# A change to a kernel

A Trainium2 kernel in raw Bass. Each change is traced through the code before it is run; then its result is given, and at the end why.

## The inputs

From the reference program:

~~~python
kernel_name = 'mk_lm_tower_d1_tok_ids1024_r4_ae537c'
~~~

The reference program's inputs, by name, type and shape:

~~~text
x: int32 [2, 2048]
L0_tok_emb_table: float32 [64, 179]
L0_tok_proj_w: float32 [77, 2112]
L0_tok_proj_b: float32 [77]
L0_tok_window: float32 [64]
L0_attn_Wq: float32 [256, 256]
L0_attn_bq: float32 [256]
L0_attn_Wk: float32 [256, 256]
L0_attn_bk: float32 [256]
L0_attn_Wv: float32 [256, 256]
L0_attn_bv: float32 [256]
L0_ffn_router_w: float32 [256, 8]
L0_ffn_router_b: float32 [8]
L0_ffn_w1: float32 [8, 256, 512]
L0_ffn_b1: float32 [8, 512]
L0_ffn_w2: float32 [8, 512, 256]
L0_ffn_b2: float32 [8, 256]
~~~

## The kernel

This version passes the check below. Parts that the changes do not touch are left out, as marked.

~~~python
from contextlib import ExitStack
import numpy as np
import concourse.bass as bass
from concourse import mybir
ALU = mybir.AluOpType
ACT = mybir.ActivationFunctionType
AX = mybir.AxisListType
F32 = mybir.dt.float32
F16 = mybir.dt.float16
BF16 = mybir.dt.bfloat16
I32 = mybir.dt.int32
P = 128
B, L = 2, 2048
TOK = B * L
V, NF, FR = 64, 33, 33
H, DE = 256, 179
DS = H - DE
NFP = 17
KZ = V + FR + 1
GRP, NG = 512, TOK // 512
NT = TOK // P
TPG = GRP // P
WCTX = 2
WIN = GRP + 2 * WCTX
KEYS = P + 2 * WCTX
EVEN = KZ - 2
HW = WIN // 2
OW = H + 8 + 1
E, FF = 8, 512
CAP = 1280
ST = CAP // P
UNIT = 2 * P
UPE = CAP // UNIT
NU = E * UPE
POS = (2 * TOK + E * (UNIT - 1)) // UNIT
BOTH = ((2 * TOK + E * (P - 1)) // P) // 2
SMALL = POS - BOTH
EARLY = 7
EARLY_CHUNKS = 2
RY = 8
AHEAD = 7
BATCH = 4
FT = FF // P
STAGES = 10
EXTRA = 384
KEX = 2 * WCTX
XB = 8
GB = 4
RING = 16
ROW = H + 16
META = E + 1
FAR = 32768.0
CHUNKS = ((0, 2), (2, 2), (4, 2), (6, 2))
EPS = 1e-5
SEGS = 4
SEG = WIN // SEGS
SEG_ROWS = NG // 2 * SEGS
LOW_ON_DVE = (0, 1, 2, 11, 12, 13, 14, 15)
BY_PRODUCT = 2
TINY = 1e-30
FLOOR = -88.0
SEED, SEED_A, SEED_B = 0x5F1FFFF9, 0.703952253, 2.38924456
R_GAIN = 0.375 * SEED_A
DFT_SCALE = 256.0
X_SCALE = 16.0
W_SCALE = 256.0
FRAMES_PER_BANK = 512 // (2 * NFP)
C_DFT = 0
C_IOTA = C_DFT + 4 * NFP
C_PART = C_IOTA + P
C_ID = C_PART + 1
C_TRI = C_ID + P
C_SUM = C_TRI + P
C_ROW97 = C_SUM + 2 * SEG_ROWS - 1
C_TOK = C_ROW97 + KZ
C_PREF = C_TOK + NT
C_BASE = C_PREF + E
C_LIM = C_BASE + E
C_DUMP = C_LIM + E
C_PAD = C_DUMP + 2 * NT
C_BLOCK = C_PAD + ST
C_FULL = C_BLOCK + TPG
C_MORE = C_FULL + NU
C_SOME = C_MORE + NU
C_ROW = C_SOME + NU
C_EXPERT = C_ROW + 1
C_INSIDE = C_EXPERT + 1
NCONST = C_INSIDE + 1
def wait(eng, sem, value):
    if isinstance(value, int) and value <= 0:
        return
    eng.wait_ge(sem, value)
def build(nc, ids_frames, ids_win, window, emb, proj_w, proj_b, wq, wk, wv, bqk, bv, wr, br,
          w1, b1, w2, b2, consts, frames_of, masks, out):
    with ExitStack() as ctx:
        def sb(name, shape, dt=F32):
            return ctx.enter_context(nc.sbuf_tensor(name, shape, dt))
        def sem(name):
            return ctx.enter_context(nc.semaphore(name))
# ... lines 100 to 105 left out
        before = sb("before", [P, E])
# ... lines 107 to 124 left out
        def carve(region, at, parts, dims, dt=F32, first=0):
            size = {F32: 4, I32: 4, F16: 2, BF16: 2}[dt]
            n = int(np.prod(dims))
            words = (n * size + 3) // 4
            ap = region[first:first + parts, at:at + words]
            if dt != F32:
                ap = ap.bitcast(dt)
            if len(dims) > 1:
                names = [f"d{i}" for i in range(len(dims))]
                ap = ap.rearrange(f"p ({' '.join(names)}) -> p {' '.join(names)}",
                                  **{m: d for m, d in zip(names[1:], dims[1:])})
            return ap
# ... lines 137 to 159 left out
        stage += stage[:2 * E - STAGES]
        mask = carve(reg_a, 0, P, [4, TPG, KEYS])
        used = 4 * TPG * KEYS
        def work(parts, dims, dt=F32):
            nonlocal used
            ap = carve(reg_a, used, parts, dims, dt)
            used += (int(np.prod(dims)) * (2 if dt in (F16, BF16) else 4) + 3) // 4
            return ap
        u = work(KZ, [2, WIN])
        gT = work(KZ, [GRP])
        sm = work(P, [TPG, KEYS])
        pr = work(P, [TPG, KEYS])
        zm = carve(reg_a, used - TPG * KEYS, KZ, [2, HW])
        prT = work(P, [GRP])
        prE = work(TPG * KEX, [TPG, 32])
        zm_odd = carve(reg_a, used, KZ, [2, HW])
        ut = work(P, [TPG, KZ])
        utE = work(TPG * KEX, [KZ])
        yT = work(KZ, [GRP])
        inv_std = work(KZ, [2, WIN])
        sd = work(SEG_ROWS, [SEG])
        rinv = work(SEG_ROWS, [SEG])
        nmx = work(P, [TPG])
        psum_row = work(P, [TPG])
        prec = work(P, [TPG])
        warm = work(P, [2])
        uE = work(KZ, [2, TPG * KEX])
        prX = work(P, [TPG * KEX])
        assert used <= 8960
        qT = carve(reg_a, 4 * TPG * KEYS + 2 * WIN, P, [2, B, KZ])
        kT = carve(reg_a, 4 * TPG * KEYS + 2 * WIN + GRP + 2 * TPG * KEYS, P, [2, B, KZ])
        projT = carve(reg_a, 4 * TPG * KEYS + 2 * WIN + 2 * B * KZ, DS, [B * FR])
        cut = 0
        def route(dims, dt=F32):
            nonlocal cut
            ap = carve(reg_r, cut, P, dims, dt)
            cut += int(np.prod(dims))
            return ap
        lg, ex, c1, p2, c2, far, cell = (route([8, E]) for _ in range(7))
        oh = route([2, 8, E])
        both = route([2, 8, E])
        picked, ordered = route([2, 8]), route([2, 8])
        vm, k1, m2_, k2, half = (route([8]) for _ in range(5))
        newly = route([E])
        assert cut <= 896
        stats = sb("stats", [P, NT, 6])
        gap, var2, half_v, seed = (sb(n, [P, NT]) for n in ("gap", "var2", "half_v", "seed"))
        wq_s = carve(reg_p, 0, P, [2, H])
        wk_s = carve(reg_p, 512, P, [2, H])
        wv_s = carve(reg_p, 1024, P, [2, H])
        wr_s = sb("wr_s", [P, 2, E])
        ta = sb("ta", [KZ, B, OW])
        tb = sb("tb", [KZ, B, OW])
        tcT = sb("tcT", [P, 2, B, KZ])
        tvT = sb("tvT", [P, 2, B, KZ])
        ball = sb("ball", [KZ, B, KZ])
        mall = sb("mall", [KZ, B, KZ])
        tmean = sb("tmean", [KZ, 4, B])
        bqk_s = sb("bqk_s", [P, 2, 2])
        br_s = sb("br_s", [P, E])
        win_s = sb("win_s", [P, 1])
        ids_f = carve(reg_h, 7722, P, [B * FR], I32)
        wd = carve(reg_h, 7788, P, [2, 2 * NFP])
        wd_hi = carve(reg_h, 7856, P, [2, 2 * NFP], F16)
        wd16 = carve(reg_h, 7890, P, [2, 2 * NFP], F16)
        bv_s = carve(reg_h, 8192, 1, [H])
        pb_col = carve(reg_h, 8448, DS, [1])
        epsr = sb("epsr", [P, 1])
        tiny = sb("tiny", [P, 1])
        r16 = sb("r16", [P, NT])
        hout = carve(reg_p, 0, P, [2, TPG, H])
        b2s = carve(reg_w, 0, P, [E, H])
        bank = [ctx.enter_context(nc.psum_tensor(f"bank{i}", [P, 512], F32)) for i in range(8)]
        bank_s = [bank[0], bank[1]]
        at_ = 2 * KEYS + 8 * E
        ranks = bank[1][:, 2 * KEYS:at_]
        totals = bank[1][0:NU, at_:at_ + E]
        flags = bank[1][0:NU, at_ + E:at_ + E + NU]
        listed = bank[1][0:1, at_ + E + NU:at_ + E + 4 * NU]
        assert at_ + E + 4 * NU <= 512
        slot_rows = nc.dram_tensor("slot_rows", [E * CAP + 2 * TOK, ROW], F32, kind="Internal").ap()
        slot_x = slot_rows.bitcast(F16)
        inv_dram = nc.dram_tensor("inv_rows", [NG, WIN], F32, kind="Internal").ap()
        ld_con_first = sem("ld_con_first")
        ld_con, ld_ids, ld_emb, ld_pw = sem("ld_con"), sem("ld_ids"), sem("ld_emb"), sem("ld_pw")
        ld_proj, ld_zc, ld_mask = sem("ld_proj"), sem("ld_zc"), sem("ld_mask")
        ld_win, ld_bias = sem("ld_win"), sem("ld_bias")
        ld_stage = [sem(f"ld_stage{k}") for k in range(STAGES)]
        ld_b2 = sem("ld_b2")
        wd_chain, wd_ready, oh_ready = sem("wd_chain"), sem("wd_ready"), sem("oh_ready")
        dft_done, sq_done, m2_done, root_done, mag_done = (sem(n) for n in (
            "dft_done", "sq_done", "m2_done", "root_done", "mag_done"))
        enc_biased, enc_turned = sem("enc_biased"), sem("enc_turned")
        enc_done, t_zero, t_chain, ta_centred = sem("enc_done"), sem("t_zero"), sem("t_chain"), sem("ta_centred")
        tcT_done, tcT_ready = sem("tcT_done"), sem("tcT_ready")
        m_done, m_ready, q_done, k_done, qk_copied, qk_ready = (sem(n) for n in (
            "m_done", "m_ready", "q_done", "k_done", "qk_copied", "qk_ready"))
        v_done, v_chain, tb_centred, b_done, b_ready = (sem(n) for n in (
            "v_done", "v_chain", "tb_centred", "b_done", "b_ready"))
        tvT_done, tvT_ready, lr_done, tabs_ready = (sem(n) for n in (
            "tvT_done", "tvT_ready", "lr_done", "tabs_ready"))
        z_ready, mz_done, zm_ready, zm_used, sd_ready, rinv_ready, inv_landed, one_landed = (sem(n) for n in (
            "z_ready", "mz_done", "zm_ready", "zm_used", "sd_ready", "rinv_ready", "inv_landed", "one_landed"))
        u_ready, g_done, g_ready, s_done, masked = (sem(n) for n in (
            "u_ready", "g_done", "g_ready", "s_done", "masked"))
        spread_done, u_half = sem("spread_done"), sem("u_half")
        exp_done, rec_ready, probs_ready, ut_done, ut_ready, pt_done = (sem(n) for n in (
            "exp_done", "rec_ready", "probs_ready", "ut_done", "ut_ready", "pt_done"))
        prT_ready, mix_done, mix_ready, o_done, hc_ready = (sem(n) for n in (
            "prT_ready", "mix_done", "mix_ready", "o_done", "hc_ready"))
        stats_ready, prE_ready, uE_ready = sem("stats_ready"), sem("prE_ready"), sem("uE_ready")
        hout_ready, scaled, pair_hi, stage_free, stage_free_v = (sem(n) for n in (
            "hout_ready", "scaled", "pair_hi", "stage_free", "stage_free_v"))
        var_chain, r_ready, x_hi, x_lo, rows_sent, fill_ready, filled = (sem(n) for n in (
            "var_chain", "r_ready", "x_hi", "x_lo", "rows_sent", "fill_ready", "filled"))
        rt_chain, second_ready, half_ready, counts_ready, ranks_done, ranks_read, slots_ready = (sem(n) for n in (
            "rt_chain", "second_ready", "half_ready", "counts_ready", "ranks_done", "ranks_read", "slots_ready"))
        l1_done, gelu_done, hi_ready, lo_ready = (sem(n) for n in (
            "l1_done", "gelu_done", "hi_ready", "lo_ready"))
        y_done, y_scaled, y_ready, b2_ready, misc_ready = (sem(n) for n in (
            "y_done", "y_scaled", "y_ready", "b2_ready", "misc_ready"))
        sent_low = [sem(f"sent_low{c}") for c in range(len(CHUNKS))]
        sent_high = [sem(f"sent_high{c}") for c in range(len(CHUNKS))]
        landed = [sem(f"landed{j}") for j in range(XB)]
        meta_landed = [sem(f"meta_landed{j}") for j in range(XB)]
        scattered, run_open = sem("scattered"), sem("run_open")
        ahead_ready, ahead_counted = sem("ahead_ready"), sem("ahead_counted")
        before_ready, totals_done, totals_read, order_ready, listed_done, table_ready = (sem(n) for n in (
            "before_ready", "totals_done", "totals_read", "order_ready", "listed_done", "table_ready"))
        hout_sent = [sem(f"hout_sent{j}") for j in range(2)]
        iota_f = con[:, C_IOTA:C_IOTA + P]
        part_f = con[:, C_PART:C_PART + 1]
        ident = con[:, C_ID:C_ID + P]
        def chunk_tiles(c):
            first, n = CHUNKS[c]
            return range(TPG * first, TPG * (first + n))
        def ended(g):
            return [c for c, (first, n) in enumerate(CHUNKS) if first + n - 1 == g]
        def chunk_of(n):
            return next(c for c in range(len(CHUNKS)) if n in chunk_tiles(c))
        def tiles_of(p):
            return 1 if EARLY <= p < EARLY + SMALL else 2
        def rows_of(p):
            return P * tiles_of(p)
        def tile_number(p, s):
            return 2 * p + s - min(max(p - EARLY, 0), SMALL)
        def tiles_after(p, j):
            s = {1: 0, FT - 1: 1}.get(j, 2)
            tiles = [(p - 1, s)] if p and s < tiles_of(p - 1) else []
            return tiles + [(p, 0), (p, 1)] if (p, j) == (POS - 1, FT - 1) else tiles
        units = con[0:NU, C_IOTA:C_IOTA + NU]
        def unit_values(engine, column, first):
            turn, last = (0, EARLY) if first < EARLY else (1, min(first + BATCH, POS))
            values = nc.values_load_multi_w_load_instructions(
                table[0:1, turn, column, first:last], engines=[engine],
                min_val=0, max_val=(UNIT * (NU - 1), E - 1)[column],
                skip_runtime_bounds_check_because="the table holds places of a sort of NU units and constants")[1]
            return {first + n: value for n, value in enumerate(values)}
        def new_values(p):
            return p == 0 or (p >= EARLY and (p - EARLY) % BATCH == 0)
        w1_v = w1.rearrange("e (k p) f -> p e k f", p=P)
        w2_v = w2.rearrange("e (k p) f -> p e k f", p=P)
        def load_stage(eng, n):
            src, k = ((w1_v, 2), (w2_v, FT))[n % 2]
            eng.dma_start(stage[n].rearrange("p (k c) -> p k c", k=k), src[:, n // 2, :, :]
                          ).then_inc(ld_stage[n % STAGES], 16)
        def pool_lows(n):
            return n - sum(m < n for m in LOW_ON_DVE)
        def wait_stage(eng, n):
            if n in LOW_ON_DVE:
                eng.wait_ge(stage_free_v, LOW_ON_DVE.index(n) + 1)
            else:
                eng.wait_ge(stage_free, pool_lows(n) + 1)
        def wait_weights(eng):
            eng.wait_ge(stage_free, pool_lows(2 * E))
            eng.wait_ge(stage_free_v, len(LOW_ON_DVE))
# ... lines 336 to 339 left out
        def _(sp):
            sp.dma_start(con[:, 0:C_PART], consts[:, 0:C_PART]).then_inc(ld_con_first, 16)
            sp.dma_start(win_s[:, :], window).then_inc(ld_con_first, 16)
            sp.dma_start(ids_f, ids_frames).then_inc(ld_ids, 16)
            for n in range(2):
# ... lines 345 to 349 left out
            sp.dma_start(pb_col, proj_b.rearrange("(p o) -> p o", o=1)).then_inc(ld_pw, 16)
            sp.wait_ge(t_zero, 1)
            for b in range(B):
                sp.dma_start(ta[0:V, b, 0:DE], emb).then_inc(ld_emb, 16)
# ... lines 354 to 371 left out
            for n in range(STAGES, 2 * E):
                wait_stage(sp, n - STAGES)
                load_stage(sp, n)
            def send_inverse(half):
                sp.wait_ge(rinv_ready, half + 1)
                sp.dma_start(inv_dram[half * (NG // 2):(half + 1) * (NG // 2), :].rearrange(
                    "g (s w) -> (g s) w", s=SEGS), rinv).then_inc(rows_sent, 16)
                sp.wait_ge(rows_sent, 16 * (half + 1))
            def spread_inverse(g):
                if g >= BY_PRODUCT + 2:
                    sp.wait_ge(u_ready, g - 1)
                wait(sp, inv_landed, 32 * (g - BY_PRODUCT))
                src = inv_dram[g:g + 1, :]
                sp.dma_start(inv_std[0:EVEN, g % 2, :], src.partition_broadcast(EVEN)).then_inc(inv_landed, 16)
                sp.dma_start(inv_std[EVEN:KZ - 1, g % 2, :], src).then_inc(inv_landed, 16)
            def send_residual(g):
                sp.wait_ge(hout_ready, (g + 1) * TPG)
                sp.dma_start(out[g * TPG:(g + 1) * TPG, :, :].rearrange("t p c -> p t c"),
                             hout[:, g % 2, :, :]).then_inc(hout_sent[g % 2], 16)
            def load_unit(p, ahead):
                if p < XB:
                    sp.wait_ge(o_done, TPG * (p + 1))
                wait(sp, l1_done, FT * (p - ahead + 1))
                b = p % XB
                wait(sp, meta_landed[b], 16 * (p // XB))
                sp.dma_start(meta[:, p, :, :],
                             slot_rows.bitcast(I32)[bass.ds(rows[p], UNIT), H:H + META].rearrange(
                                 "(s p) c -> p s c", p=P)).then_inc(meta_landed[b], 16)
                sp.dma_start_transpose(out=xT[b], in_=slot_x[bass.ds(rows[p], UNIT), 0:2 * H]
                                       ).then_inc(landed[b], 16)
            rows = {}
            def fill(first):
                sp.wait_ge(fill_ready, 2)
                for e in range(first, first + 2):
                    sp.dma_start(slot_rows[e * CAP:(e + 1) * CAP, :].rearrange("(p t) c -> p t c", p=P),
                                 x2w[:, 0:ST, :]).then_inc(filled, 16)
            send_inverse(0)
            spread_inverse(2)
            spread_inverse(3)
            fill(0)
            fill(2)
            send_inverse(1)
            fill(4)
            spread_inverse(4)
            fill(6)
            sp.dma_start(out[NT:NT + ST, :, :].rearrange("t p c -> (t p) c").rearrange(
                "(p t) c -> p t c", p=P), x2w[:, 0:ST, 0:H]).then_inc(filled, 16)
            spread_inverse(5)
            for g in range(NG):
                if g == 2:
                    wait_weights(sp)
                    sp.dma_start(b2s, b2.partition_broadcast(P)).then_inc(ld_b2, 16)
                if g == NG - 2:
                    for c in range(EARLY_CHUNKS):
                        sp.wait_ge(sent_low[c], 16 * len(chunk_tiles(c)))
                        sp.wait_ge(sent_high[c], 16 * len(chunk_tiles(c)))
                    sp.wait_ge(table_ready, 1)
                    rows.update(unit_values(mybir.EngineType.SP, 0, 0))
                    for p in range(3):
                        load_unit(p, 3)
                if g == NG - 1:
                    load_unit(3, 3)
                send_residual(g)
                if g + 6 < NG:
                    spread_inverse(g + 6)
            for p in range(4, EARLY):
                load_unit(p, 3)
            sp.wait_ge(table_ready, 2)
            for p in range(EARLY, POS):
                if new_values(p):
                    rows.update(unit_values(mybir.EngineType.SP, 0, p))
                if p == EARLY:
                    for c in range(EARLY_CHUNKS, len(CHUNKS)):
                        sp.wait_ge(sent_low[c], 16 * len(chunk_tiles(c)))
                        sp.wait_ge(sent_high[c], 16 * len(chunk_tiles(c)))
                load_unit(p, AHEAD)
            sp.wait_ge(scattered, 16 + 16 * tile_number(POS, 0))
        @block.gpsimd
        def _(pool):
            nc.gpsimd.dma_start(br_s[:, :], br.partition_broadcast(P)).then_inc(scattered, 16)
            nc.gpsimd.memset(ta[:, :, :], 0.0).then_inc(t_zero, 1)
            nc.gpsimd.memset(tb[:, :, :], 0.0).then_inc(t_zero, 1)
            nc.gpsimd.memset(sixteen[:, :], X_SCALE).then_inc(t_zero, 1)
            nc.gpsimd.memset(tiny[:, :], TINY / DFT_SCALE ** 2).then_inc(t_zero, 1)
            nc.gpsimd.memset(x2w, 0.0).then_inc(fill_ready, 1)
            def pair_low(n):
                dst = (w1s, w2s)[n % 2]
                pool.wait_ge(pair_hi, n + 1)
                nc.gpsimd.tensor_tensor(dst[:, 1, n // 2, :, :].rearrange("p k c -> p (k c)"), stage[n],
                                        dst[:, 0, n // 2, :, :].rearrange("p k c -> p (k c)"),
                                        ALU.subtract).then_inc(stage_free, 1)
            for n in range(2 * E):
                if n not in LOW_ON_DVE:
                    pair_low(n)
            pool.wait_ge(filled, 16 * (E + 1))
            def send_rows(c, side):
                pool.wait_ge(slots_ready, c + 1)
                for n in chunk_tiles(c):
                    pool.wait_ge(x_lo, n + 1)
                    nc.gpsimd.indirect_dma_start(
                        out=slot_rows,
                        out_offset=bass.IndirectOffsetOnAxis(ap=slots[:, side, n:n + 1], axis=0),
                        in_=x2w[:, n % RING, :], in_offset=None).then_inc((sent_low, sent_high)[side][c], 16)
            for c in range(len(CHUNKS)):
                send_rows(c, 0)
                send_rows(c, 1)
            for j in range(2):
                pool.wait_ge(hout_sent[j], 8 * NG)
            for p in range(POS):
                if p in (0, EARLY):
                    pool.wait_ge(table_ready, 1 if p < EARLY else 2)
                due_seen = pool.value_load(table[0:1, 0 if p < EARLY else 1, 2, p:p + 1], min_val=16,
                                           max_val=16 + 32 * POS)
                pool.wait_ge(scattered, due_seen)
                pool.sem_inc(run_open, 1)
                pool.wait_ge(meta_landed[p % XB], 16 * (p // XB + 1))
                for s in range(tiles_of(p)):
                    pool.wait_ge(y_ready, tile_number(p, s) + 1)
                    nc.gpsimd.indirect_dma_start(
                        out=out.rearrange("t p c -> (t p) c"),
                        out_offset=bass.IndirectOffsetOnAxis(ap=meta[:, p, s, 0:1], axis=0),
                        in_=y[:, p % RY, s, :], in_offset=None, compute_op=ALU.add).then_inc(scattered, 16)
        @block.scalar
        def _(act):
            act.wait_ge(t_zero, 4)
            nc.scalar.activation(warm[:, 0:1], sixteen[:, 0:1], ACT.Sqrt)
            def pair_high(n):
                act.wait_ge(ld_stage[n % STAGES], 16 * (n // STAGES + 1))
                if n >= 2 * E // 2 - 1:
                    act.wait_ge(z_ready, 2)
                if n in LOW_ON_DVE:
                    nc.scalar.activation((w1s, w2s)[n % 2][:, 0, n // 2, :, :].rearrange("p k c -> p (k c)"), stage[n],
                                         ACT.Copy, scale=W_SCALE).then_inc(pair_hi, 1)
                    return
                nc.scalar.activation(stage[n], stage[n], ACT.Copy, scale=W_SCALE).then_inc(scaled, 1)
                act.wait_ge(scaled, pool_lows(n) + 1)
                nc.scalar.activation((w1s, w2s)[n % 2][:, 0, n // 2, :, :].rearrange("p k c -> p (k c)"), stage[n],
                                     ACT.Copy).then_inc(pair_hi, 1)
            for c, (first, n) in enumerate(chunks):
                act.wait_ge(dft_done, c + 1)
                nc.scalar.activation(sq[:, first:first + n, :, :].rearrange("p f r j -> p (f r j)"),
                                     dft_bank[c][:, 0:n * 2 * NFP], ACT.Square).then_inc(sq_done, 1)
            for c, (first, n) in enumerate(chunks):
                act.wait_ge(m2_done, c + 1)
                nc.scalar.activation(root[:, first:first + n, :], m2[:, first:first + n, :], ACT.Sqrt,
                                     scale=1.0 / DFT_SCALE ** 2, bias=tiny[:, 0:1]).then_inc(root_done, 1)
            for n in range(2):
                pair_high(n)
            act.wait_ge(enc_done, 1)
            act.wait_ge(ld_pw, 32)
            nc.scalar.activation(projT, bank[1][0:DS, 0:B * FR], ACT.Identity, bias=pb_col).then_inc(enc_biased, 1)
            for n in range(2, 6):
                pair_high(n)
            def deviations(half):
                act.wait_ge(zm_used, NG // 2 * (half + 1))
                act.wait_ge(misc_ready, 5)
                wait(act, rinv_ready, half)
                nc.scalar.activation(sd, bank[2 + half][0:SEG_ROWS, 0:SEG], ACT.Sqrt, scale=1.0 / H,
                                     bias=epsr[0:SEG_ROWS, 0:1]).then_inc(sd_ready, 1)
            deviations(0)
            act.wait_ge(q_done, 1)
            nc.scalar.activation(qT[:, :, :, :].rearrange("p j b k -> p (j b k)"), bank[6][:, 0:2 * B * KZ],
                                 ACT.Copy).then_inc(qk_copied, 1)
            act.wait_ge(k_done, 1)
            nc.scalar.activation(kT[:, :, :, :].rearrange("p j b k -> p (j b k)"), bank[7][:, 0:2 * B * KZ],
                                 ACT.Copy).then_inc(qk_copied, 1)
            pair_high(6)
            act.wait_ge(b_done, 1)
            nc.scalar.activation(ball[:, :, :].rearrange("p b k -> p (b k)"), bank[4][0:KZ, 0:B * KZ],
                                 ACT.Copy, scale=-H ** -0.5).then_inc(b_ready, 1)
            pair_high(7)
            def copy_g(g):
                act.wait_ge(g_done, g + 1)
                wait(act, s_done, g)
                nc.scalar.activation(gT, bank[4][0:KZ, :], ACT.Copy).then_inc(g_ready, 1)
            def copy_ut(g):
                act.wait_ge(ut_done, g + 1)
                wait(act, mix_done, g)
                nc.scalar.activation(ut.rearrange("p t k -> p (t k)"), bank[5][:, 0:TPG * KZ],
                                     ACT.Copy).then_inc(ut_ready, 1)
                nc.scalar.activation(utE, bank[5][0:TPG * KEX, TPG * KZ:(TPG + 1) * KZ],
                                     ACT.Copy).then_inc(ut_ready, 1)
            def exps(g, t):
                if t == 0:
                    wait(act, pt_done, g)
                act.wait_ge(masked, TPG * g + t + 1)
                nc.scalar.activation(pr[:, t, :], sm[:, t, :], ACT.Exp, bias=nmx[:, t:t + 1], scale=-1.0,
                                     accum_out=psum_row[:, t:t + 1]).then_inc(exp_done, 1)
            def copy_prT(g):
                act.wait_ge(pt_done, g + 1)
                wait(act, mix_done, g)
                nc.scalar.activation(prT, bank[3][:, :], ACT.Copy).then_inc(prT_ready, 1)
            def rows_high(c, tiles):
                act.wait_ge(r_ready, c + 1)
                act.wait_ge(filled, 16 * (E + 1))
                for n in tiles:
                    if n >= RING:
                        old = chunk_of(n - RING)
                        act.wait_ge(sent_low[old], 16 * len(chunk_tiles(old)))
                        act.wait_ge(sent_high[old], 16 * len(chunk_tiles(old)))
                    nc.scalar.activation(x2[:, n % RING, 0:H], hc[:, n, 0:H], ACT.Copy,
                                         scale=r16[:, n:n + 1]).then_inc(x_hi, 1)
            def residual_rows(g, tiles=range(TPG)):
                wait(act, hout_sent[g % 2], 16 * (g // 2))
                for t in tiles:
                    n = TPG * g + t
                    act.wait_ge(hc_ready, n + 1)
                    nc.scalar.activation(hout[:, g % 2, t, :], hc[:, n, 0:H], ACT.Identity,
                                         bias=hc[:, n, OW - 1:OW]).then_inc(hout_ready, 1)
            def route_halves(c):
                n = len(chunk_tiles(c))
                act.wait_ge(second_ready, c + 1)
                nc.scalar.activation(half[:, 0:n], m2_[:, 0:n], ACT.Tanh, scale=-0.5).then_inc(half_ready, 1)
            def evict(g, t):
                n = TPG * g + t
                act.wait_ge(o_done, n + 1)
                nc.scalar.activation(hc[:, n, :], bank[6 + t % 2][:, 0:OW], ACT.Copy).then_inc(hc_ready, 1)
# ... lines 589 to 618 left out
                    copy_ut(g + 1)
                    for c in ended(g - 1):
                        rows_high(c, chunk_tiles(c)[1:3])
                    for c in ended(g - 2):
                        rows_high(c, chunk_tiles(c)[7:])
                    copy_prT(g + 1)
                if not more:
                    residual_rows(g - 1)
                if more2:
                    copy_g(g + 2)
                if more:
                    for c in ended(g - 1):
                        rows_high(c, chunk_tiles(c)[3:6])
                if g == 3:
                    act.wait_ge(ld_b2, 16)
                    nc.scalar.activation(b2s.rearrange("p e c -> p (e c)"), b2s.rearrange("p e c -> p (e c)"),
                                         ACT.Copy, scale=X_SCALE * W_SCALE).then_inc(b2_ready, 1)
                if g == NG - 2:
                    nc.scalar.activation(warm[:, 0:1], epsr[:, :], ACT.Gelu)
            def stages_of_rows(g):
                act.wait_ge(stage_free, pool_lows(2 * E))
                act.wait_ge(stage_free_v, LOW_ON_DVE.index(13 + g) + 1)
            copy_g(0)
            for n in range(8, 11):
                pair_high(n)
            deviations(1)
            nc.scalar.activation(warm[:, 1:2], epsr[:, :], ACT.Exp)
            for t in range(TPG):
                exps(0, t)
            copy_ut(0)
            pair_high(11)
            copy_prT(0)
            copy_g(1)
            pair_high(12)
            pair_high(13)
            for g in range(NG):
                attend(g)
            last = len(CHUNKS) - 1
            def gelu(p, j):
                n = FT * p + j
                act.wait_ge(l1_done, n + 1)
                wait(act, lo_ready, n - GB + 1)
                nc.scalar.activation(gel[:, n % GB, 0:rows_of(p)], bank[(0, 2, 3)[n % 3]][:, 0:rows_of(p)], ACT.Gelu,
                                     bias=b1s[:, bass.ds(expert[p], 1), j:j + 1].rearrange("p e f -> p (e f)"),
                                     scale=1.0 / (X_SCALE * W_SCALE)).then_inc(gelu_done, 1)
            def weighted(p, s):
                n = tile_number(p, s)
                if s == 0:
                    act.wait_ge(meta_landed[p % XB], 16 * (p // XB + 1))
                    if p >= RY:
                        act.wait_ge(run_open, p - RY + UPE + 1)
                act.wait_ge(y_done, n + 1)
                nc.scalar.activation(y[:, p % RY, s, :], bank[4 + n % 4][:, 0:H], ACT.Copy,
                                     scale=metaf[:, p, s, 1:META][:, bass.ds(expert[p], 1)]).then_inc(y_scaled, 1)
            act.wait_ge(ld_bias, 16)
            expert = {}
            for p in range(POS):
                if new_values(p):
                    act.wait_ge(table_ready, 1 if p < EARLY else 2)
                    expert.update(unit_values(mybir.EngineType.Activation, 1, p))
                for j in range(FT):
                    gelu(p, j)
                    if (p, j) == (0, 1):
                        rows_high(last, chunk_tiles(last)[0:2])
                    if (p, j) == (0, 3):
                        route_halves(last)
                    if (p, j) == (1, 0):
                        rows_high(last, chunk_tiles(last)[2:4])
                    if (p, j) == (1, 1):
                        rows_high(last, chunk_tiles(last)[4:6])
                    if (p, j) == (1, 2):
                        rows_high(last, chunk_tiles(last)[6:])
                    if (p, j) == (1, 3):
                        residual_rows(NG - 1)
                    for tile in tiles_after(p, j):
                        weighted(*tile)
        @block.vector
        def _(dve):
            chain = {}
            def then(ins, s):
                chain[id(s)] = chain.get(id(s), 0) + 1
                ins.then_inc(s, 1)
                dve.wait_ge(s, chain[id(s)])
            dve.wait_ge(ld_con_first, 32)
            wdf = wd.rearrange("p a b -> p (a b)")
            then(nc.vector.tensor_scalar(wdf, con[:, C_DFT:C_DFT + 4 * NFP], win_s[:, 0:1], DFT_SCALE,
                                         ALU.mult, ALU.mult), wd_chain)
            then(nc.vector.tensor_copy(wd_hi.rearrange("p a b -> p (a b)"), wdf), wd_chain)
            nc.vector.tensor_copy(wd16[0:V, :, :], wd_hi[0:V, :, :]).then_inc(wd_ready, 1)
            nc.vector.tensor_tensor(wd16[V:P, :, :], wd[V:P, :, :], wd_hi[V:P, :, :],
                                    ALU.subtract).then_inc(wd_ready, 1)
            dve.wait_ge(ld_ids, 16)
            for first, n in chunks:
                nc.vector.tensor_tensor(
                    onehot[:, first:first + n, :],
                    ids_f[:, first:first + n].unsqueeze(2).to_broadcast([P, n, V]),
                    con[:, C_IOTA:C_IOTA + V].unsqueeze(1).to_broadcast([P, n, V]),
                    ALU.is_equal).then_inc(oh_ready, 1)
            for c, (first, n) in enumerate(chunks):
                dve.wait_ge(sq_done, c + 1)
                nc.vector.tensor_tensor(m2[:, first:first + n, :], sq[:, first:first + n, 0, :],
                                        sq[:, first:first + n, 1, :], ALU.add).then_inc(m2_done, 1)
            for c, (first, n) in enumerate(chunks):
                dve.wait_ge(root_done, c + 1)
                nc.vector.scalar_tensor_tensor(mag[:, first:first + n, :], m2[:, first:first + n, :], 0.0,
                                               root[:, first:first + n, :], ALU.is_gt, ALU.mult).then_inc(mag_done, 1)
            dve.wait_ge(ld_win, 32)
            dve.wait_ge(ld_con, 16)
            for n in range(2):
                nc.vector.tensor_scalar(zall[0:V, n * (NG // 2):(n + 1) * (NG // 2), :].rearrange("p g w -> p (g w)"),
                                        ids[n], part_f[0:V, :], None, ALU.is_equal).then_inc(z_ready, 1)
            nc.vector.memset(epsr[:, :], EPS).then_inc(misc_ready, 1)
            nc.vector.tensor_copy(tri_b[:, :], con[:, C_TRI:C_TRI + P]).then_inc(misc_ready, 1)
            nc.vector.memset(ones_b[:, :], 1.0).then_inc(misc_ready, 1)
            nc.vector.tensor_copy(base_b[:, :], con[:, C_BASE:C_BASE + E]).then_inc(misc_ready, 1)
            nc.vector.memset(before[:, :], 0.0).then_inc(misc_ready, 1)
            dve.wait_ge(fill_ready, 1)
            nc.vector.tensor_copy(x2i[:, 0:ST, H], con[:, C_PAD:C_PAD + ST]).then_inc(fill_ready, 1)
            def pair_low(n):
                dst = (w1s, w2s)[n % 2]
                dve.wait_ge(pair_hi, n + 1)
                nc.vector.scalar_tensor_tensor(dst[:, 1, n // 2, :, :].rearrange("p k c -> p (k c)"), stage[n], W_SCALE,
                                               dst[:, 0, n // 2, :, :].rearrange("p k c -> p (k c)"),
                                               ALU.mult, ALU.subtract).then_inc(stage_free_v, 1)
            for n in range(2):
                pair_low(n)
            dve.wait_ge(ld_emb, 32)
            dve.wait_ge(t_zero, 4)
            dve.wait_ge(enc_turned, 1)
            then(nc.vector.tensor_copy(ta[V:V + FR, :, DE:H],
                                       bank[2][V:V + FR, 0:B * DS].rearrange("p (b d) -> p b d", b=B)), t_chain)
            def centre(tab_ap, src, m, chain_sem, done):
                then(nc.vector.tensor_reduce(tmean[:, m, :], src, AX.X, ALU.add), chain_sem)
                then(nc.vector.tensor_scalar(tmean[:, m + 1, :], tmean[:, m, :], 1.0 / H, None,
                                             ALU.mult), chain_sem)
                nc.vector.tensor_tensor(tab_ap[:, :, 0:H], src,
                                        tmean[:, m + 1, :].unsqueeze(2).to_broadcast([KZ, B, H]),
                                        ALU.subtract).then_inc(done, 1)
                nc.vector.tensor_copy(tab_ap[:, :, OW - 1], tmean[:, m + 1, :]).then_inc(done, 1)
            centre(ta, ta[:, :, 0:H], 0, t_chain, ta_centred)
            dve.wait_ge(tcT_done, 1)
            nc.vector.tensor_copy(tcT[:, :, :, :].rearrange("p k b z -> p (k b z)"),
                                  bank[4][:, 0:2 * B * KZ]).then_inc(tcT_ready, 1)
            dve.wait_ge(m_done, 1)
            nc.vector.tensor_copy(mall[:, :, :].rearrange("p b k -> p (b k)"), bank[5][0:KZ, 0:B * KZ]).then_inc(m_ready, 1)
            pair_low(2)
            dve.wait_ge(ld_zc, 32)
            def times_z(g):
                dve.wait_ge(mz_done, g + 1)
                if g >= 2:
                    dve.wait_ge(zm_used, g - 1)
                bk, to = ((0, zm), (6, zm_odd))[g % 2]
                for hf in range(2):
                    nc.vector.tensor_tensor(to[:, hf, :], bank[bk + hf][0:KZ, 0:HW],
                                            zall[:, g, hf * HW:(hf + 1) * HW], ALU.mult).then_inc(zm_ready, 1)
            def invert(half):
                dve.wait_ge(sd_ready, half + 1)
                wait(dve, rows_sent, 16 * half)
                wait(dve, spread_done, 2 * BY_PRODUCT * half)
                nc.vector.reciprocal(rinv, sd).then_inc(rinv_ready, 1)
            for g in range(4):
                times_z(g)
            invert(0)
            dve.wait_ge(qk_copied, 2)
            dve.wait_ge(ld_proj, 16 * 6)
            for n, dst in enumerate((qT, kT)):
                nc.vector.tensor_copy(dst[:, :, :, KZ - 1],
                                      bqk_s[:, n, :].unsqueeze(2).to_broadcast([P, 2, B])).then_inc(qk_ready, 1)
            def firsts(tokens):
                return tokens[:, KEX:WIN].rearrange("k (t c) -> k t c", c=P)[:, :, P - KEX:P]
            def normed(g):
                wait(dve, ut_done, g - 1)
                dve.wait_ge(inv_landed, 32 * (g - BY_PRODUCT + 1))
                nc.vector.tensor_tensor(uE[:, g % 2, :].rearrange("k (t c) -> k t c", c=KEX),
                                        firsts(zall[:, g, :]), firsts(inv_std[:, g % 2, :]), ALU.mult).then_inc(uE_ready, 1)
                nc.vector.tensor_tensor(u[:, g % 2, :], zall[:, g, :], inv_std[:, g % 2, :], ALU.mult).then_inc(u_ready, 1)
            def normed_by_product(g):
                for hf, spread in enumerate((bank[2], bank[5])):
                    cols = slice(hf * HW, (hf + 1) * HW)
                    dve.wait_ge(spread_done, 2 * g + hf + 1)
                    nc.vector.tensor_tensor(u[0:KZ - 1, g, cols], zall[0:KZ - 1, g, cols], spread[0:KZ - 1, 0:HW],
                                            ALU.mult).then_inc((u_half, u_ready)[hf], 1)
                dve.wait_ge(one_landed, 32)
                dve.wait_ge(u_half, g + 1)
                dve.wait_ge(u_ready, g + 1)
                nc.vector.tensor_copy(uE[:, g, :].rearrange("k (t c) -> k t c", c=KEX),
                                      firsts(u[:, g, :])).then_inc(uE_ready, 1)
            def scores(g):
                dve.wait_ge(s_done, g + 1)
                wait(dve, exp_done, TPG * g)
                for t in range(TPG):
                    nc.vector.tensor_tensor_reduce(
                        out=sm[:, t, :], in0=bank_s[t // 2][:, (t % 2) * KEYS:(t % 2 + 1) * KEYS],
                        in1=mask[:, g % 4, t, :], scale=1.0, scalar=3e38, op0=ALU.add, op1=ALU.min,
                        accum_out=nmx[:, t:t + 1]).then_inc(masked, 1)
            def probs(g):
                dve.wait_ge(exp_done, TPG * (g + 1))
                nc.vector.reciprocal(prec, psum_row).then_inc(rec_ready, 1)
                dve.wait_ge(rec_ready, g + 1)
                nc.vector.tensor_tensor(prX.rearrange("p (t c) -> p t c", c=KEX), pr[:, :, P:KEYS],
                                        prec.unsqueeze(2).to_broadcast([P, TPG, KEX]), ALU.mult).then_inc(probs_ready, 1)
                nc.vector.tensor_tensor(pr[:, :, 0:P], pr[:, :, 0:P], prec.unsqueeze(2).to_broadcast([P, TPG, P]),
                                        ALU.mult).then_inc(probs_ready, 1)
            def last_keys(g):
                dve.wait_ge(pt_done, g + 1)
                wait(dve, mix_done, g)
                nc.vector.tensor_tensor(
                    prE, bank[7][0:TPG * KEX, EXTRA:EXTRA + 32].unsqueeze(1).to_broadcast([TPG * KEX, TPG, 32]),
                    con[0:TPG * KEX, C_BLOCK:C_BLOCK + TPG].unsqueeze(2).to_broadcast([TPG * KEX, TPG, 32]),
                    ALU.mult).then_inc(prE_ready, 1)
            def spreads(g, tiles):
                for t in tiles:
                    n = TPG * g + t
                    dve.wait_ge(hc_ready, n + 1)
                    nc.vector.bn_stats(stats[:, n, :], hc[:, n, 0:H]).then_inc(stats_ready, 1)
# ... lines 834 to 836 left out
            def var_step(ins):
                ins.then_inc(var_chain, 1)
                var_steps[0] += 1
                return var_steps[0]
            def step(ins):
                ins.then_inc(rt_chain, 1)
                rt_steps[0] += 1
                return rt_steps[0]
# ... lines 845 to 872 left out
            def over_e(v, n):
                return v[:, 0:n].unsqueeze(2).to_broadcast([P, n, E])
            def over_t(col, n):
                return con[:, col:col + E].unsqueeze(1).to_broadcast([P, n, E])
# ... lines 877 to 968 left out
            def own_key(keys, to):
                done = step(tt(under, keys, diagonal, ALU.mult))
                dve.wait_ge(rt_chain, done)
                done = step(red(to, under, AX.X, ALU.add))
                dve.wait_ge(rt_chain, done)
            def rank_keys():
                step(tt(under, key, mine.to_broadcast([NU, NU]), ALU.is_lt))
                done = step(tt(run_under, key, run_key.to_broadcast([NU, NU]), ALU.is_lt))
                dve.wait_ge(rt_chain, done)
                step(red(place, under, AX.X, ALU.add))
                done = step(red(run_place, run_under, AX.X, ALU.add))
                dve.wait_ge(rt_chain, done)
            def of_units(column):
                return con[0:NU, column:column + NU].rearrange("u (e j) -> u e j", j=UPE)
# ... lines 983 to 1041 left out
            def copy_table(turn):
                dve.wait_ge(listed_done, turn + 1)
                if turn == 0:
                    step(copy(early_key, flags))
                copy(table[0:1, turn, :, :].rearrange("o c u -> o (c u)"), listed).then_inc(table_ready, 1)
            def rows_low(c, tiles):
                for n in tiles:
                    dve.wait_ge(x_hi, n + 1)
                    row = x2[:, n % RING, :]
                    stt(row[:, H:2 * H], hc[:, n, 0:H], r16[:, n:n + 1], row[:, 0:H],
                        ALU.mult, ALU.subtract).then_inc(x_lo, 1)
# ... lines 1053 to 1112 left out
            def pair(p, j):
                n = FT * p + j
                if j == 0:
                    wait(dve, y_done, tile_number(p - 1, 0) if p > 1 else 0)
                dve.wait_ge(gelu_done, n + 1)
                cols = slice(0, rows_of(p))
                ts(hT[:, p % 2, 0, j, cols], gel[:, n % GB, cols], X_SCALE, None, ALU.mult).then_inc(hi_ready, 1)
                dve.wait_ge(hi_ready, n + 1)
                stt(hT[:, p % 2, 1, j, cols], gel[:, n % GB, cols], X_SCALE, hT[:, p % 2, 0, j, cols],
                    ALU.mult, ALU.subtract).then_inc(lo_ready, 1)
            def biased(p, s):
                dve.wait_ge(y_scaled, tile_number(p, s) + 1)
                stt(y[:, p % RY, s, :], b2s[:, bass.ds(expert[p], 1), :].rearrange("p e c -> p (e c)"),
                    metaf[:, p, s, 1:META][:, bass.ds(expert[p], 1)], y[:, p % RY, s, :],
                    ALU.mult, ALU.add).then_inc(y_ready, 1)
# ... lines 1128 to 1214 left out
            def sums(g):
                half, row = g // (NG // 2), g % (NG // 2) * SEGS
                pe.wait_ge(zm_ready, 2 * (g + 1))
                for n in range(SEGS):
                    at_ = C_SUM + SEG_ROWS - 1 - row - n
                    last = mm(bank[2 + half][0:SEG_ROWS, 0:SEG], con[0:KZ, at_:at_ + SEG_ROWS],
                              (zm, zm_odd)[g % 2][:, n // 2, n % 2 * SEG:(n % 2 + 1) * SEG],
                              start=(row + n == 0), stop=(row + n == SEG_ROWS - 1))
                last.then_inc(zm_used, 1)
            def values():
                pe.wait_ge(u_half, BY_PRODUCT)
                for b in range(B):
                    for kt in range(2):
                        mm(bank[2][0:KZ, b * H:(b + 1) * H], tcT[:, kt, b, :], wv_s[:, kt, :],
                           start=(kt == 0), stop=False)
                    last = mm(bank[2][0:KZ, b * H:(b + 1) * H], con[0:1, C_ROW97:C_ROW97 + KZ], bv_s[0:1, :],
                              start=False, stop=True)
                last.then_inc(v_done, 1)
            def turn_values():
                pe.wait_ge(tb_centred, 2)
                pe.wait_ge(ut_ready, 2)
                for kt in range(2):
                    for b in range(B):
                        at_ = (kt * B + b) * KZ
                        last = nc.tensor.transpose(bank[5][:, at_:at_ + KZ], tb[:, b, kt * P:(kt + 1) * P],
                                                   ident[0:KZ, 0:KZ])
                last.then_inc(tvT_done, 1)
            def router_tables():
                pe.wait_ge(tvT_ready, 1)
                for n, src in enumerate((tcT, tvT)):
                    for b in range(B):
                        at_ = (n * B + b) * E
                        for kt in range(2):
                            last = mm(bank[6][0:KZ, at_:at_ + E], src[:, kt, b, :], wr_s[:, kt, :],
                                      start=(kt == 0), stop=(kt == 1))
                last.then_inc(lr_done, 1)
# ... lines 1251 to 1265 left out
            def spread_product(g):
                pe.wait_ge(rinv_ready, 1)
                wait(pe, u_ready, g)
                for hf, spread in enumerate((bank[2], bank[5])):
                    for n in range(2):
                        row = g * SEGS + 2 * hf + n
                        last = mm(spread[0:KZ - 1, n * SEG:(n + 1) * SEG],
                                  ident[0:SEG_ROWS, row:row + 1].to_broadcast([SEG_ROWS, KZ - 1]), rinv,
                                  start=True, stop=True)
                    last.then_inc(spread_done, 1)
# ... lines 1276 to 1284 left out
            def table_times_u(g):
                pe.wait_ge(u_ready, g + 1)
                pe.wait_ge(u_half, min(g + 1, BY_PRODUCT))
                pe.wait_ge(one_landed, 32)
                pe.wait_ge(b_ready, 1)
                wait(pe, g_ready, g)
                mm(bank[4][0:KZ, :], ball[:, g // (NG // B), :], u[:, g % 2, WCTX:WCTX + GRP], start=True, stop=True).then_inc(g_done, 1)
# ... lines 1292 to 1304 left out
            def turn_u(g):
                wait(pe, ut_ready, 2 * g)
                pe.wait_ge(u_ready, max(g + 1, BY_PRODUCT))
                pe.wait_ge(uE_ready, g + 1)
                for t in range(TPG):
                    nc.tensor.transpose(bank[5][:, t * KZ:(t + 1) * KZ], u[:, g % 2, t * P:(t + 1) * P],
                                        ident[0:KZ, 0:KZ])
                nc.tensor.transpose(bank[5][0:TPG * KEX, TPG * KZ:(TPG + 1) * KZ], uE[:, g % 2, :],
                                    ident[0:KZ, 0:KZ]).then_inc(ut_done, 1)
# ... lines 1314 to 1325 left out
            def mix(g):
                pe.wait_ge(prT_ready, g + 1)
                pe.wait_ge(ut_ready, 2 * (g + 1))
                wait(pe, mix_ready, g)
                for t in range(TPG):
                    mm(bank[2][0:KZ, t * P:(t + 1) * P], ut[:, t, :], prT[:, t * P:(t + 1) * P],
                       start=(t == 0), stop=False)
                pe.wait_ge(prE_ready, g + 1)
                mm(bank[2][0:KZ, :].rearrange("k (t q) -> k t q", q=P)[:, :, P - 32:P], utE, prE,
                   start=False, stop=True).then_inc(mix_done, 1)
            def residual(g, tiles=range(TPG)):
                pe.wait_ge(mix_ready, g + 1)
                if g == 0:
                    pe.wait_ge(tabs_ready, 2)
                ta_b, tb_b = ta[:, g // (NG // B), :], tb[:, g // (NG // B), :]
                for t in tiles:
                    wait(pe, hc_ready, TPG * g + t - 1)
                    mm(bank[6 + t % 2][:, 0:OW], zall[:, g, WCTX + t * P:WCTX + (t + 1) * P], ta_b,
                       start=True, stop=False)
                    mm(bank[6 + t % 2][:, 0:OW], yT[:, t * P:(t + 1) * P], tb_b, start=False,
                       stop=True).then_inc(o_done, 1)
# ... lines 1347 to 1364 left out
            def count_early():
                pe.wait_ge(before_ready, EARLY_CHUNKS)
                pe.wait_ge(masked, TPG * (NG - 1))
                mm(totals, ones_b[:, 0:NU], before_b[:, :], start=True, stop=True).then_inc(totals_done, 1)
            def count_late():
                tiles = chunk_tiles(len(CHUNKS) - 1)
                pe.wait_ge(counts_ready, len(CHUNKS))
                mm(totals, ones_b[:, 0:NU], before_b[:, :], start=True, stop=False)
                for n in tiles:
                    last = mm(totals, ones_b[:, 0:NU], counts[:, n, :], start=False, stop=(n == tiles[-1]))
                last.then_inc(totals_done, 1)
            def count_ahead():
                pe.wait_ge(ahead_ready, 1)
                pe.wait_ge(ranks_read, len(CHUNKS))
                mm(flags, ones_b[0:NU, 0:NU], ahead_b[:, :], start=True, stop=True).then_inc(ahead_counted, 1)
            def list_units(turn):
                pe.wait_ge(order_ready, turn + 1)
                pe.wait_ge(ranks_read, 2 if turn == 0 else len(CHUNKS))
                if turn == 0:
                    mm(flags, early_sign[:, :], con[0:NU, C_ID:C_ID + NU], start=True, stop=True)
                for n, column in enumerate((con[0:NU, C_ROW:C_ROW + 1], con[0:NU, C_EXPERT:C_EXPERT + 1], due[:, :])):
                    last = mm(listed[:, n * NU:(n + 1) * NU], column, turns[:, :], start=True, stop=True)
                last.then_inc(listed_done, 1)
# ... lines 1388 to 1439 left out
            def layer2(p, s):
                n = tile_number(p, s)
                pe.wait_ge(lo_ready, FT * (p + 1))
                wait(pe, y_scaled, n - 3)
                for f in range(FT):
                    for hp, wp in ((0, 0), (0, 1), (1, 0)):
                        last = mm(bank[4 + n % 4][:, 0:H], hT[:, p % 2, hp, f, s * P:(s + 1) * P],
                                  w2s[:, wp, bass.ds(expert[p], 1), f, :].rearrange("p e c -> p (e c)"),
                                  start=(f == 0 and hp == 0 and wp == 0), stop=(f == FT - 1 and hp == 1))
                last.then_inc(y_done, 1)
# ... lines 1450 to 1466 left out
def constants():
# ... lines 1468 to 1478 left out
    con[:, C_DFT:C_DFT + 4 * NFP] = np.tile(dft.reshape(V, -1), (2, 1))
# ... lines 1480 to 1523 left out
def kernel(**inputs):
# ... lines 1525 to 1530 left out
    ids_frames = np.ascontiguousarray(
        np.tile(np.stack([padded[:, f * V:f * V + V] for f in range(FR)], 1).reshape(B * FR, V).T, (2, 1)))
# ... lines 1533 to 1540 left out
    arrays = {
        "ids_frames": ids_frames, "ids_win": ids_win, "window": np.tile(a["L0_tok_window"].reshape(V, 1), (2, 1)),
# ... lines 1543 to 1549 left out
    aps = [nc.dram_tensor(name, v.shape, mybir.dt.from_np(v.dtype), kind="ExternalInput").ap()
           for name, v in arrays.items()]
    out = nc.dram_tensor("out", (NT + ST, P, H), F32, kind="ExternalOutput").ap()
# ... lines 1553 to 1556 left out
~~~

## The check

Each version is built for the chip and then run in the instruction-level simulator with its race detector on. The run must end, and the outputs must be finite and agree with the reference within bounds. A version can fail by a data race, a semaphore race, a deadlock, NaN or inf, wrong values, a read of memory that it has not written, or a refusal by the build. The simulator fills memory that was never written with NaN and refuses most reads of bytes that still belong to an earlier tile. The race detector takes semaphore waits and drains, with what follows from them, as order. Queue order serves between TensorE's matmuls and transposes, except in the row-tile case below; on another engine it does not order a compute instruction's write after an earlier compute instruction's read, whatever the distance. It also counts as data races, when nothing orders them, two engines on one PSUM bank and 32-partition quadrant, reads included; two matmuls from different row tiles of one tiling mode into one bank and quadrant; and two Pool instructions in which different Q7 cores both read or both write the same 16 partitions, the cores being counted from each operand's start partition. A wait on an engine's compute instruction covers its earlier compute instructions. Most reads of SBUF or PSUM bytes last written under another tensor's name are refused, padding included.

## Change 1, to the kernel above

~~~diff
--- before.py
+++ after.py
@@ -240,7 +240,7 @@
         slot_rows = nc.dram_tensor("slot_rows", [E * CAP + 2 * TOK, ROW], F32, kind="Internal").ap()
         slot_x = slot_rows.bitcast(F16)
         inv_dram = nc.dram_tensor("inv_rows", [NG, WIN], F32, kind="Internal").ap()
-        ld_con_first = sem("ld_con_first")
+        ld_con_first, tiny_set = sem("ld_con_first"), sem("tiny_set")
         ld_con, ld_ids, ld_emb, ld_pw = sem("ld_con"), sem("ld_ids"), sem("ld_emb"), sem("ld_pw")
         ld_proj, ld_zc, ld_mask = sem("ld_proj"), sem("ld_zc"), sem("ld_mask")
         ld_win, ld_bias = sem("ld_win"), sem("ld_bias")
@@ -452,7 +452,6 @@
             nc.gpsimd.memset(ta[:, :, :], 0.0).then_inc(t_zero, 1)
             nc.gpsimd.memset(tb[:, :, :], 0.0).then_inc(t_zero, 1)
             nc.gpsimd.memset(sixteen[:, :], X_SCALE).then_inc(t_zero, 1)
-            nc.gpsimd.memset(tiny[:, :], TINY / DFT_SCALE ** 2).then_inc(t_zero, 1)
             nc.gpsimd.memset(x2w, 0.0).then_inc(fill_ready, 1)
             def pair_low(n):
                 dst = (w1s, w2s)[n % 2]
@@ -493,7 +492,8 @@
                         in_=y[:, p % RY, s, :], in_offset=None, compute_op=ALU.add).then_inc(scattered, 16)
         @block.scalar
         def _(act):
-            act.wait_ge(t_zero, 4)
+            act.wait_ge(t_zero, 3)
+            act.wait_ge(tiny_set, 1)
             nc.scalar.activation(warm[:, 0:1], sixteen[:, 0:1], ACT.Sqrt)
             def pair_high(n):
                 act.wait_ge(ld_stage[n % STAGES], 16 * (n // STAGES + 1))
@@ -699,6 +699,7 @@
                 chain[id(s)] = chain.get(id(s), 0) + 1
                 ins.then_inc(s, 1)
                 dve.wait_ge(s, chain[id(s)])
+            nc.vector.memset(tiny[:, :], TINY / DFT_SCALE ** 2).then_inc(tiny_set, 1)
             dve.wait_ge(ld_con_first, 32)
             wdf = wd.rearrange("p a b -> p (a b)")
             then(nc.vector.tensor_scalar(wdf, con[:, C_DFT:C_DFT + 4 * NFP], win_s[:, 0:1], DFT_SCALE,
@@ -743,7 +744,7 @@
             for n in range(2):
                 pair_low(n)
             dve.wait_ge(ld_emb, 32)
-            dve.wait_ge(t_zero, 4)
+            dve.wait_ge(t_zero, 3)
             dve.wait_ge(enc_turned, 1)
             then(nc.vector.tensor_copy(ta[V:V + FR, :, DE:H],
                                        bank[2][V:V + FR, 0:B * DS].rearrange("p (b d) -> p b d", b=B)), t_chain)
~~~

### Trace

1. The hunks, in order.
   - Semaphores: `tiny_set = sem("tiny_set")` is added beside `ld_con_first`.
   - Pool: the memset of `tiny` with its `t_zero` increment is removed; `ta`, `tb`, `sixteen` keep theirs, and `x2w` with `fill_ready` follows.
   - Scalar: `act.wait_ge(t_zero, 4)` becomes `act.wait_ge(t_zero, 3)` plus `act.wait_ge(tiny_set, 1)`.
   - Vector, head: memset of `tiny[:, :]`, [128, 1] F32, with `.then_inc(tiny_set, 1)`, ahead of `dve.wait_ge(ld_con_first, 32)`.
   - Vector, before the `ta[V:V + FR, :, DE:H]` copy: `dve.wait_ge(t_zero, 4)` becomes 3.

2. Count on `t_zero`. The remaining increments are `ta` (1), `tb` (2), `sixteen` (3), all on Pool. The waits printed are `sp.wait_ge(t_zero, 1)`, Scalar 3, Vector 3. Does any printed wait still ask for 4? None does; the maximum reachable is 3 and both changed waits ask exactly that. No starvation follows from the printed lines.

3. Meaning of `sp.wait_ge(t_zero, 1)`: it guards the DMAs into `ta[0:V, b, 0:DE]`. The first increment could in principle come from another memset if Pool instructions completed out of order. The Trainium skill says the Q7 cores run each instruction in their own order, and that an instruction completes only when all eight cores are done. Each core does its share of `ta` before its share of `tb`, so `tb` cannot complete before `ta`. The value 1 therefore means `ta`, and the change does not touch these three or their order.

4. Readers of `tiny`. The printed reader is `bias=tiny[:, 0:1]` in the `root` activations on Scalar. Scalar first passes `act.wait_ge(tiny_set, 1)` at the head of its stream. The only increment of `tiny_set` is the Vector memset, one in total, so 1 means the memset is complete. A read before the write is closed by that wait. The allocation `tiny = sb("tiny", [P, 1])` has its own name, so the bytes are written under `tiny`.

5. Does any earlier user of those bytes race with the new memset? `tiny` is its own sbuf tensor, not a `carve` of a region, and no other printed line writes it. The memset is the first touch; no write-after-read exists.

6. Can the new wait cycle? The Vector memset stands ahead of every wait in its stream: only the definitions `chain = {}` and `then` precede it. It waits for nothing, so `tiny_set` reaches 1 unconditionally. Pool's three memsets likewise come after only a DMA issue. Scalar leaves its head in every case.

7. Was the old `t_zero` 4 also covering something else? A wait on an engine's compute instruction covers its earlier compute instructions. At 4 it covered `ta`, `tb`, `sixteen`, `tiny`; at 3 it covers `ta`, `tb`, `sixteen`. On Scalar the following read is `sixteen[:, 0:1]`, third, covered. On Vector the `ta` copy needs `ta`, and `centre` on `tb` later needs `tb`; both covered. The br load on `scattered` was never covered by it, being a DMA with its own semaphore.

8. Does Vector need `tiny`? No printed Vector line reads it. Vector's own wait of 3 comes long after its memset anyway.

9. Neighbours on Vector. The next instruction is the `tensor_scalar` writing `wdf` from `con` and `win_s`; `tiny` shares no bytes with these. Its result is chained through `wd_chain` with counts 1 and 2 keyed by `id(s)`; the memset does not use `then`, so the counts do not shift. The memset has no SBUF inputs, so the two-input quadrant hang of the skill page on VectorE cannot begin with it.

10. Legality and value. Vector `memset` of F32 to SBUF is used already: `nc.vector.memset(epsr[:, :], EPS)`, same shape. The value 1e-30 / 65536 is about 1.5e-35, above the smallest normal fp32 1.18e-38, and the same as before. The m2 scale multiplies by 1/65536, unchanged.

11. Semaphore budget. The Trainium skill states 256 hardware semaphores per NeuronCore. The printed names are to be counted roughly: load group 11 plus `ld_stage` 10 plus `ld_b2`, about 22; the tuples from `wd_chain` to `y_ready` come to about 105; lists add 4 + 4 + 8 + 8; the last groups add about 12 with `hout_sent`. The sum is near 160 and one more fits, short of any unseen reservation.

12. Pool after the removal. `x2w` now follows `sixteen` directly; different bytes, both memset writes, with `fill_ready` still incremented once on Pool and once on Vector. Two Pool memsets each starting at partition 0 put the same cores on the same partitions. Vector's `dve.wait_ge(fill_ready, 1)` keeps its meaning, since its own increment follows that wait.

13. Weighing: no fault emerged. The riskiest access is the Scalar read of `tiny` as bias of the `root` activation, now written by another engine; `act.wait_ge(tiny_set, 1)` closes it. The forecast is that the version passes.

Verdict before the run: it passes the check (chance of passing: 96 in 100).

### Result

The version passed the check.

## Why change 1 passed

A near version failed with a semaphore race:

~~~text
SemaphoreRace: SP (I-62) waits for semaphore $132 t_zero >= 1, which can be met by DVE (I-4540) (incremented it to 1) and also by Pool (I-802) (incremented it to 2), Pool (I-803) (incremented it to 3), Pool (I-804) (incremented it to 4): on hardware the wait may pass after either.
~~~

From that version to this one:

~~~diff
--- before.py
+++ after.py
@@ -241,5 +241,5 @@
         slot_x = slot_rows.bitcast(F16)
         inv_dram = nc.dram_tensor("inv_rows", [NG, WIN], F32, kind="Internal").ap()
-        ld_con_first = sem("ld_con_first")
+        ld_con_first, tiny_set = sem("ld_con_first"), sem("tiny_set")
         ld_con, ld_ids, ld_emb, ld_pw = sem("ld_con"), sem("ld_ids"), sem("ld_emb"), sem("ld_pw")
         ld_proj, ld_zc, ld_mask = sem("ld_proj"), sem("ld_zc"), sem("ld_mask")
@@ -493,5 +493,6 @@
         @block.scalar
         def _(act):
-            act.wait_ge(t_zero, 4)
+            act.wait_ge(t_zero, 3)
+            act.wait_ge(tiny_set, 1)
             nc.scalar.activation(warm[:, 0:1], sixteen[:, 0:1], ACT.Sqrt)
             def pair_high(n):
@@ -699,5 +700,5 @@
                 ins.then_inc(s, 1)
                 dve.wait_ge(s, chain[id(s)])
-            nc.vector.memset(tiny[:, :], TINY / DFT_SCALE ** 2).then_inc(t_zero, 1)
+            nc.vector.memset(tiny[:, :], TINY / DFT_SCALE ** 2).then_inc(tiny_set, 1)
             dve.wait_ge(ld_con_first, 32)
             wdf = wd.rearrange("p a b -> p (a b)")
@@ -744,5 +745,5 @@
                 pair_low(n)
             dve.wait_ge(ld_emb, 32)
-            dve.wait_ge(t_zero, 4)
+            dve.wait_ge(t_zero, 3)
             dve.wait_ge(enc_turned, 1)
             then(nc.vector.tensor_copy(ta[V:V + FR, :, DE:H],
~~~

The weakest place is `sp.wait_ge(t_zero, 1)`, which guards the DMAs into `ta[0:V, b, 0:DE]`. It relies on the first increment of `t_zero` being Pool's memset of `ta`. Moving the memset of `tiny` to Vector keeps this because the memset increments its own semaphore, `.then_inc(tiny_set, 1)`. `t_zero` is then raised by Pool alone, in the order `ta`, `tb`, `sixteen`, and the value 1 can mean only `ta`.

The near version wrote `.then_inc(t_zero, 1)` on the Vector memset, which stands ahead of every wait in its stream. The message names it: SP's wait `t_zero >= 1` "can be met by DVE (I-4540)" and also by Pool's I-802, I-803 and I-804. SP could then load `emb` into `ta` while the zeroing of `ta` was still pending.

The reader of `tiny`, the `root` activation with `bias=tiny[:, 0:1]`, stays ordered by `act.wait_ge(tiny_set, 1)`. The two waits lowered to 3 match the three increments left. The deciding rule, that an increment which a wait does not count, but by which it can also be met, must be ordered after the wait or after the increments that it counts, is the one behind the message. The Trainium skill supports the premise: engines run in parallel and synchronize only through semaphores.

On a chip. No chip run of this version is shown, and a pass in the simulator leaves that open.

The trace in hindsight. Step 3 decided it: "The value 1 therefore means `ta`" is what the near version broke, and steps 2 and 4 close the two counts and the moved write. Step 3 did not say that a second engine's unordered increment of `t_zero` would break it, though the separate `tiny_set` in steps 4 and 6 supplies the protection.

Step 11 miscounts: the printed tuples from `wd_chain` to the line of `y_ready` hold 88 names, not about 105, and the printed semaphores come to 146 with `tiny_set`, not near 160. Its conclusion stands, since the pass settles that the extra semaphore builds. Step 6's claim that Vector's memset waits on nothing is borne out by the near version, where DVE's increment could come first.

To carry over. When a memset moves to another engine, check every wait on the semaphore it used to raise, above all low thresholds such as `t_zero >= 1`: a second engine's unordered increment lets such a wait pass for the wrong write.
